# A change to a kernel

A Trainium2 kernel in raw Bass. Each change is traced through the code before it is run; then its result is given, and at the end why.

## The inputs

From the reference program:

~~~python
kernel_name = 'mk_decoder_postln_d1_seqx_r4_689a29'
~~~

The reference program's inputs, by name, type and shape:

~~~text
x: float32 [8, 256, 512]
fside_S2_0: float32 [256]
ctx_2048: float32 [8, 256, 512]
L0_attn_q1_w: float32 [512, 512]
L0_attn_k1_w: float32 [512, 512]
L0_attn_q2_w: float32 [512, 512]
L0_attn_k2_w: float32 [512, 512]
L0_attn_v_w: float32 [512, 512]
L0_attn_o_w: float32 [512, 512]
L0_attn_lambda_param: float32 [16]
L0_xattn_k: float32 [32, 512]
L0_ffn_w1: float32 [1365, 512]
L0_ffn_w3: float32 [1365, 512]
L0_ffn_w2: float32 [512, 1365]
~~~

## The kernel

This version passes the check below. Parts that the changes do not touch are left out, as marked.

~~~python
from contextlib import ExitStack
import numpy as np
import concourse.bass as bass
from concourse import mybir
F32 = mybir.dt.float32
F16 = mybir.dt.float16
I32 = mybir.dt.int32
ALU = mybir.AluOpType
ACT = mybir.ActivationFunctionType
AX = mybir.AxisListType.X
RMAX = bass.bass_isa.ReduceOp.max
RADD = bass.bass_isa.ReduceOp.add
ds = bass.ds
P = 128
B, S, D = 8, 256, 512
H, HD = 16, 32
KC = D // P
SB = S // P
PER_BLK = P // HD
NBLK = H // PER_BLK
FILTERS, CH = 32, 8
# ... lines 22 to 33 left out
def wait(eng, sem, value):
    if not (isinstance(value, int) and value <= 0):
        eng.wait_ge(sem, value)
def wait_alone(eng, sem, value, passed):
    if not (isinstance(value, int) and value <= 0):
        eng.wait_ge(sem, value)
        if not isinstance(value, int):
            eng.sem_inc(passed, 1)
class Chain:
    def __init__(self, eng, sem, base=0, passed=None):
        self.eng, self.sem, self.base, self.passed, self.n = eng, sem, base, passed, 0
    def then(self, ins):
        self.n += 1
        ins.then_inc(self.sem, 1)
        wait_alone(self.eng, self.sem, self.base + self.n, self.passed)
RSQRT_STEPS = 1 + 1 + 3 * 4
def rsqrt(chain, eng, out, var, tmp, which=slice(None)):
# ... lines 51 to 53 left out
    for _ in range(3):
# ... lines 55 to 58 left out
def prepare(nc, t, d):
    with ExitStack() as ctx:
        sb = lambda name, shape, dt: ctx.enter_context(nc.sbuf_tensor(name, shape, dt))
        sem = lambda name: ctx.enter_context(nc.semaphore(name))
# ... lines 63 to 67 left out
        lam = sb("lam", [P, H], F32)
# ... lines 69 to 82 left out
        def _(sp):
            sp.dma_start(filt[:], d["filt"]).then_inc(filt_loaded, 16)
            sp.dma_start(lam[:], d["lam"].rearrange("(o h) -> o h", o=1).broadcast_to([P, H])).then_inc(lam_loaded, 16)
# ... lines 86 to 95 left out
        def _(pool):
            pool.memset(t["ident"][:], 0.0).then_inc(ident_zero, 1)
            pool.wait_ge(ident_zero, 1)
            pool.affine_select(out=t["ident"][:], in_=t["ident"][:], compare_op=ALU.not_equal, fill=1.0, base=0,
# ... lines 100 to 104 left out
        def _(act):
# ... lines 106 to 108 left out
            for i in range(6):
                act.activation(t["w_hi"][:, i, :], w_stage[:, i, :], ACT.Copy, scale=t["scale"][:, CQ1 + i:CQ1 + i + 1]).then_inc(w_hi_ready, 1)
        @block.vector
        def _(dve):
            ch = Chain(dve, prep_chain)
            ch.then(dve.memset(part_max[:], 0.0))
            dve.wait_ge(filt_loaded, 16)
            ch.then(dve.tensor_reduce(part_max[0:FILTERS, CK:CK + 1], filt[:], AX, ALU.max, apply_absolute_value=True))
            dve.wait_ge(lam_loaded, 16)
            ch.then(dve.tensor_reduce(part_max[:, CLAM:CLAM + 1], lam[:], AX, ALU.max, apply_absolute_value=True))
            ch.then(dve.tensor_scalar(part_max[:, CLAM:CLAM + 1], part_max[:, CLAM:CLAM + 1], 1.0, None, ALU.add))
            for i in range(6):
                dve.wait_ge(w_loaded[i], 16)
                ch.then(dve.tensor_reduce(part_max[:, CQ1 + i:CQ1 + i + 1], w_stage[:, i, :], AX, ALU.max, apply_absolute_value=True))
            dve.wait_ge(x_loaded, 16)
            dve.tensor_reduce(part_max[:, CX:CX + 1], x_stage[:], AX, ALU.max, apply_absolute_value=True).then_inc(max_ready, 1)
            dve.wait_ge(all_max, 1)
            ch.then(dve.tensor_scalar(maxima[:], maxima[:], 1e-30, None, ALU.max))
            ch.then(dve.tensor_scalar(pow2[:].bitcast(I32), maxima[:].bitcast(I32), EXP_MASK, None, ALU.bitwise_and))
            ch.then(dve.reciprocal(t["scale"][:], pow2[:]))
            ch.then(dve.tensor_scalar(t["scale"][:, CX:CO + 1], t["scale"][:, CX:CO + 1], 4.0, None, ALU.mult))
            ch.then(dve.tensor_scalar(t["scale"][:, CK:CK + 1], t["scale"][:, CK:CK + 1], 8192.0, None, ALU.mult))
            ch.then(dve.tensor_scalar(t["scale"][:, CLAM:CLAM + 1], t["scale"][:, CLAM:CLAM + 1], 0.5, None, ALU.mult))
            ch.then(dve.reciprocal(t["unscale"][:], t["scale"][:]))
            un = t["unscale"]
            ch.then(dve.tensor_tensor(tmp[:, 0:1], un[:, CX:CX + 1], un[:, CX:CX + 1], ALU.mult))
            ch.then(dve.tensor_tensor(tmp[:, 2:3], un[:, CQ1:CQ1 + 1], un[:, CK1:CK1 + 1], ALU.mult))
            ch.then(dve.tensor_tensor(tmp[:, 3:4], un[:, CQ2:CQ2 + 1], un[:, CK2:CK2 + 1], ALU.mult))
            ch.then(dve.tensor_scalar(t["score_scale"][:], tmp[:, 2:4], tmp[:, 0:1], float(HD) ** -0.5, ALU.mult, ALU.mult))
            ch.then(dve.tensor_tensor(tmp[:, 1:2], un[:, CX:CX + 1], un[:, CLAM:CLAM + 1], ALU.mult))
            ch.then(dve.tensor_tensor(tmp[:, 2:3], un[:, CV:CV + 1], un[:, CO:CO + 1], ALU.mult))
            ch.then(dve.tensor_tensor(t["attn_unscale"][:], tmp[:, 1:2], tmp[:, 2:3], ALU.mult))
            ch.then(dve.memset(t["mix_factor"][:, :, 0], 1.0))
            ch.then(dve.tensor_scalar(t["mix_factor"][:, :, 0], t["mix_factor"][:, :, 0], t["scale"][:, CLAM:CLAM + 1], None, ALU.mult))
            ch.then(dve.tensor_scalar(t["mix_factor"][:, :, 1], lam[:], t["scale"][:, CLAM:CLAM + 1], -1.0, ALU.mult, ALU.mult))
            ch.then(dve.tensor_scalar(t["neg_score_scale"][:], t["score_scale"][:], -1.0, None, ALU.mult))
            dve.nop().then_inc(scaled, 1)
            dve.wait_ge(filt_hi_ready, 1)
            dve.scalar_tensor_tensor(out=filt_halves[:, 1, :], in0=filt[:], scalar=t["scale"][0:FILTERS, CK:CK + 1],
                                     in1=filt_halves[:, 0, :], op0=ALU.mult, op1=ALU.subtract).then_inc(filt_lo_ready, 1)
            for i in range(6):
# ... lines 150 to 158 stand in the diff
TOEP_FILTERS = 8
TOEP_PARTS = 3 * FILTERS // TOEP_FILTERS
PAIRS = 2 * NBLK
COPIES = PER_BLK * 3
def attention(nc, t, d):
    with ExitStack() as ctx:
        sb = lambda name, shape, dt: ctx.enter_context(nc.sbuf_tensor(name, shape, dt))
        sem = lambda name: ctx.enter_context(nc.semaphore(name))
        w_hi, w_lo, ident = t["w_hi"], t["w_lo"], t["ident"]
        w4 = lambda w, i: w[:, i, :].rearrange("p (c n) -> p c n", c=KC)
        xT = sb("xT", [P, 2, KC * S], F32)
        x_hi = sb("x_hi", [P, 2, KC * S], F16)
        x_lo = sb("x_lo", [P, 2, KC * S], F16)
        qk = sb("qk", [P, 2, 4, 2, S], F16)
        stack = sb("stack", [3 * HD, 2, NBLK, PER_BLK, 2, S], F16)
        v = sb("v", [P, 2, SB, D], F32)
        row_max = sb("row_max", [P, 2, 2, SB], F32)
        neg_bias = sb("neg_bias", [P, 2, 2, SB], F32)
        probs = sb("probs", [P, 4, 2, SB, S], F32)
        sums = sb("sums", [P, 4, 2, SB], F32)
# ... lines 179 to 185 stand in the diff
        x_rows = sb("x_rows", [P, SB, D], F32)
        resid = sb("resid", [P, SB, D], F32)
        stats = sb("stats", [P, SB, 6], F32)
        moments = sb("moments", [P, SB, 2], F32)
        rstd = sb("rstd", [P, SB], F32)
        nt = [sb(f"newton{k}", [P, SB], F32) for k in range(2)]
        y1 = sb("y1", [P, 2, SB, D], F32)
        w_chunk = sb("w_chunk", [P, 3, CHUNK], F32)
        ps_s = ctx.enter_context(nc.psum_tensor("ps_s", [P, 4, SB, S], F32))
        ps_t = ctx.enter_context(nc.psum_tensor("ps_t", [P, SB, S], F32))
        ps_o = ctx.enter_context(nc.psum_tensor("ps_o", [P, 512], F32))
        ps_p = ctx.enter_context(nc.psum_tensor("ps_p", [P, 2, S], F32))
        ps_g = ctx.enter_context(nc.psum_tensor("ps_g", [P, 512], F32))
        xT_loaded, rows_loaded, chunk_loaded, y1_stored = sem("xT_loaded"), sem("rows_loaded"), sem("chunk_loaded"), sem("y1_stored")
        chunk_summed = sem("chunk_summed")
        x_hi_ready, x_lo_ready = sem("x_hi_ready"), sem("x_lo_ready")
        qk_done, qk_hi, qk_lo, stacked = sem("qk_done"), sem("qk_hi"), sem("qk_lo"), sem("stacked")
        v_done, v_ready = sem("v_done"), sem("v_ready")
        scores_done, max_done, bias_ready, exp_done = sem("scores_done"), sem("max_done"), sem("bias_ready"), sem("exp_done")
        inv_done, coef_ready, scaled2_ready, mix_done = sem("inv_done"), sem("coef_ready"), sem("scaled2_ready"), sem("mix_done")
        tr_done, mixedT_ready, pv_done, o_hi_ready, o_lo_ready = (
            sem("tr_done"), sem("mixedT_ready"), sem("pv_done"), sem("o_hi_ready"), sem("o_lo_ready"))
        proj_done, resid_done, stats_done, moments_done = sem("proj_done"), sem("resid_done"), sem("stats_done"), sem("moments_done")
        rstd_chain, y1_ready, yT_done, yT_ready = sem("rstd_chain"), sem("y1_ready"), sem("yT_done"), sem("yT_ready")
        passed = sem("passed_attention")
        block = ctx.enter_context(nc.Block())
        PREPARE, FIRST, FULL, LAST, DRAIN = (
            dict(project=p, attend=a, close=c) for p, a, c in
            ((True, False, False), (True, True, False), (True, True, True), (False, True, True), (False, False, True)))
        def steps(eng, step):
            step(-1, 1, PREPARE, None)
            step(0, 0, FIRST, PREPARE)
            with eng.Fori(1, B - 2, 2) as b:
                step(b, 1, FULL, FIRST)
                step(b + 1, 0, FULL, FULL)
            step(B - 1, 1, LAST, FULL)
            step(B, 0, DRAIN, LAST)
        def lagging(b, par, slot, lag, now):
            if slot >= lag:
                return (b, slot - lag, par) if now["attend"] else None
            return (b - 1, slot - lag + H, 1 - par) if now["close"] else None
        @block.sync
        def _(sp):
            def step(b, par, now, before):
                n, m = b + 1, b - 1
                if now["project"]:
                    if before is None:
                        sp.dma_start(xT[:, 0, :], d["xT"][:, 0:KC * S]).then_inc(xT_loaded, 16)
                    wait_alone(sp, x_hi_ready, n, passed)
                    wait_alone(sp, x_lo_ready, n, passed)
                    wait_alone(sp, xT_loaded, 16 * (n + 1), passed)
                    sp.dma_start(xT[:, par, :], d["xT"][:, ds((n + 1) * (KC * S), KC * S)]).then_inc(xT_loaded, 16)
                    wait_alone(sp, chunk_summed, n * 3, passed)
                    sp.dma_start(w_chunk[:], d["wffn"][:, :, ds(n * CHUNK, CHUNK)]).then_inc(chunk_loaded, 16)
                for blk in range(NBLK):
                    if now["attend"] and blk == 2:
                        wait_alone(sp, resid_done, b * SB, passed)
                        sp.dma_start(x_rows[:].rearrange("p (o s) n -> p o s n", o=1),
                                     d["x"][ds(b, 1)].rearrange("o (s p) n -> p o s n", p=P)).then_inc(rows_loaded, 16)
                    if now["close"] and blk == 3:
                        wait_alone(sp, y1_ready, (m + 1) * SB, passed)
                        sp.dma_start(d["y1_rows"][ds(m, 1)].rearrange("o (s p) n -> p o s n", p=P),
                                     y1[:, 1 - par, :, :].rearrange("p (o s) n -> p o s n", o=1)).then_inc(y1_stored, 16)
                        wait_alone(sp, y1_stored, 16 * (m + 1), passed)
                    if now["project"]:
                        wait_alone(sp, qk_lo, n * PAIRS + 2 * blk + 2, passed)
                        if now["attend"]:
                            wait_alone(sp, scores_done, b * H + 4 * blk + 4, passed)
                        wait_alone(sp, stacked, (n * NBLK + blk) * COPIES * 16, passed)
                        for j in range(PER_BLK):
                            for row, halves in enumerate((slice(0, 3, 2), slice(0, 4, 3), slice(1, 3))):
                                sp.dma_start(stack[HD * row:HD * row + HD, :, blk, j, :, :],
                                             qk[HD * j:HD * j + HD, blk % 2, halves, :, :]).then_inc(stacked, 16)
# ... lines 259 to 277 stand in the diff
                    pe.wait_ge(x_lo_ready, n + 1)
                for slot in range(H):
                    if now["attend"]:
                        blk, j = slot // PER_BLK, slot % PER_BLK
                        if j == 0:
                            pe.wait_ge(stacked, (b * NBLK + blk + 1) * COPIES * 16)
                        wait(pe, exp_done, b * H + slot - 1)
                        for w in range(2):
                            for s in range(SB):
                                ins = pe.matmul(ps_s[:, 2 * (slot % 2) + w, s, :], stack[:, 0, blk, j, w, s * P:s * P + P],
                                                stack[:, 1, blk, j, w, :], start=True, stop=True)
                        ins.then_inc(scores_done, 1)
                    if now["project"] and slot % 2 == 0:
                        blk, w_at = slot // 4, slot % 4
                        wait(pe, qk_lo, n * PAIRS + slot // 2)
                        for i in range(2):
                            for c in range(KC):
                                for k, (w, x) in enumerate(((w_hi, x_hi), (w_hi, x_lo), (w_lo, x_hi))):
# ... lines 296 to 322 stand in the diff
                                                y1[:, 1 - par, s, (2 * k + c) * P:(2 * k + c + 1) * P], ident[:],
                                                start=True, stop=True, is_transpose=True, skip_group_check=True)
                        ins.then_inc(yT_done, 1)
                    if (at := lagging(b, par, slot, TR_LAG, now)) is not None:
                        q, h, _ = at
                        pe.wait_ge(mix_done, q * H + h + 1)
# ... lines 329 to 335 stand in the diff
                        q, h, qp = at
                        blk, j = h // PER_BLK, h % PER_BLK
                        if h == 0:
                            pe.wait_ge(v_ready, (q + 1) * SB)
                        if j == 0:
                            wait(pe, o_lo_ready, q * NBLK + blk)
                        pe.wait_ge(mixedT_ready, q * H + h + 1)
                        for kb in range(SB):
                            ins = pe.matmul(ps_o[HD * j:HD * j + HD, 0:S], v[:, qp, kb, h * HD:h * HD + HD], mixedT[:, h % 2, kb, :],
                                            start=(kb == 0), stop=(kb == SB - 1), skip_group_check=True)
                        if j == PER_BLK - 1:
                            ins.then_inc(pv_done, 1)
            steps(pe, step)
        @block.scalar
        def _(act):
            def load_scale(name, at):
                reg = act.alloc_register(name)
                act.reg_load(reg, at.bitcast(I32))
                return reg
            x_scale = load_scale("x_scale", t["scale"][0:1, CX:CX + 1])
            score_scale = [load_scale(f"score_scale{w}", t["score_scale"][0:1, w:w + 1]) for w in range(2)]
            def split_x(n, par):
                act.wait_ge(xT_loaded, (n + 1) * 16)
                wait(act, v_done, (n - 1) * SB)
                act.activation(x_hi[:, par, :], xT[:, par, :], ACT.Copy, scale=x_scale).then_inc(x_hi_ready, 1)
            def toeplitz(part):
                which, at = part % 3, part // 3 * TOEP_FILTERS
                if which < 2:
                    src, width, dst = d["filt_halves"], D, d["toeplitz"][at:at + TOEP_FILTERS, which]
                else:
                    src, width, dst = d["filt_whole"], NEAR, d["toeplitz_near"][at:at + TOEP_FILTERS]
                src = bass.AP(tensor=src.tensor, offset=(which % 2 * FILTERS + at) * (width + P) + P,
                              ap=[[width + P, TOEP_FILTERS], [-1, P], [1, width]])
                act.dma_start(dst, src).then_inc(t["toep_written"], 16)
            def step(b, par, now, before):
                n, m = b + 1, b - 1
                if before is None:
                    split_x(0, 0)
# ... lines 374 to 379 stand in the diff
                        for w in range(2):
                            for s in range(SB):
                                ins = act.activation(probs[:, slot % 4, w, s, :], ps_s[:, 2 * (slot % 2) + w, s, :], ACT.Exp,
                                                     bias=neg_bias[:, slot % 2, w, s:s + 1], scale=score_scale[w],
                                                     accum_out=sums[:, slot % 4, w, s:s + 1])
                        ins.then_inc(exp_done, 1)
                    if now["project"] and slot % 2 == 0:
                        blk, w = slot // 4, slot // 2 % 2
                        act.wait_ge(qk_done, n * PAIRS + slot // 2 + 1)
                        if w == 0:
                            wait(act, stacked, (n * NBLK + blk - 1) * COPIES * 16)
                        act.copy(qk[:, blk % 2, 0:4:2, w, :], ps_p[:]).then_inc(qk_hi, 1)
                    if (at := lagging(b, par, slot, TR_LAG, now)) is not None:
                        q, h, _ = at
                        act.wait_ge(tr_done, q * H + h + 1)
                        act.copy(mixedT[:, h % 2, :, :], ps_t[:]).then_inc(mixedT_ready, 1)
                    if (at := lagging(b, par, slot, PV_LAG, now)) is not None and at[1] % PER_BLK == PER_BLK - 1:
                        q, h, _ = at
                        blk = h // PER_BLK
                        act.wait_ge(pv_done, q * NBLK + blk + 1)
                        act.copy(o_hi[:, blk, :], ps_o[:, 0:S]).then_inc(o_hi_ready, 1)
                    if now["project"] and slot in V_SLOTS:
                        s = V_SLOTS.index(slot)
# ... lines 403 to 413 stand in the diff
            act.wait_ge(yT_ready, 2 * B)
        @block.gpsimd
        def _(pool):
            def step(b, par, now, before):
                m = b - 1
                for slot in range(H):
                    if (at := lagging(b, par, slot, COEF_LAG, now)) is not None:
                        q, h, _ = at
                        wait_alone(pool, coef_ready, q * H + h + 1, passed)
                        wait_alone(pool, mix_done, q * H + h - 1, passed)
                        pool.tensor_tensor(scaled2[:, h % 2], probs[:, h % 4, 1], coef[:, h % 4, 1].unsqueeze(2).broadcast_to([P, SB, S]),
                                           ALU.mult).then_inc(scaled2_ready, 1)
                    if now["close"] and slot == STATS_SLOTS[-1]:
                        wait_alone(pool, moments_done, (m + 1) * SB, passed)
                        rsqrt(Chain(pool, rstd_chain, m * RSQRT_STEPS, passed), pool, rstd[:], moments[:, :, 1], nt)
            steps(pool, step)
        @block.vector
        def _(dve):
            def split_x(n, par):
                dve.wait_ge(x_hi_ready, n + 1)
                wait(dve, v_done, (n - 1) * SB)
                dve.scalar_tensor_tensor(out=x_lo[:, par, :], in0=xT[:, par, :], scalar=t["scale"][:, CX:CX + 1],
                                         in1=x_hi[:, par, :], op0=ALU.mult, op1=ALU.subtract).then_inc(x_lo_ready, 1)
            def step(b, par, now, before):
                n, m = b + 1, b - 1
                if before is None:
                    split_x(0, 0)
                for slot in range(H):
                    if now["attend"]:
                        dve.wait_ge(scores_done, b * H + slot + 1)
                        if isinstance(b, int) and b * H + slot >= 2 or not isinstance(b, int):
                            dve.wait_ge(exp_done, b * H + slot - 1)
                        hp = slot % 2
                        dve.tensor_reduce(row_max[:, hp], ps_s[:, 2 * hp:2 * hp + 2], AX, ALU.max).then_inc(max_done, 1)
                    coefs = lagging(b, par, slot, COEF_LAG, now)
                    if coefs is not None:
                        q, h, _ = coefs
                        dve.wait_ge(exp_done, q * H + h + 1)
                        dve.reciprocal(inv[:, h % 4], sums[:, h % 4]).then_inc(inv_done, 1)
                    if now["attend"]:
                        dve.wait_ge(max_done, b * H + slot + 1)
                        dve.tensor_tensor(neg_bias[:, hp], row_max[:, hp], t["neg_score_scale"][:].unsqueeze(2).broadcast_to([P, 2, SB]),
                                          ALU.mult).then_inc(bias_ready, 1)
                    if coefs is not None:
                        q, h, _ = coefs
                        dve.wait_ge(inv_done, q * H + h + 1)
                        dve.tensor_tensor(coef[:, h % 4], inv[:, h % 4], t["mix_factor"][:, h, :].unsqueeze(2).broadcast_to([P, 2, SB]),
                                          ALU.mult).then_inc(coef_ready, 1)
                    if now["project"] and slot % 2 == 1:
                        blk, w = slot // 4, slot // 2 % 2
                        dve.wait_ge(qk_hi, n * PAIRS + slot // 2 + 1)
                        dve.tensor_tensor(qk[:, blk % 2, 1:4:2, w, :], ps_p[:], qk[:, blk % 2, 0:4:2, w, :], ALU.subtract).then_inc(qk_lo, 1)
# ... lines 466 to 474 stand in the diff
                        q, h, _ = at
                        blk = h // PER_BLK
                        dve.wait_ge(o_hi_ready, q * NBLK + blk + 1)
                        dve.tensor_tensor(o_lo[:, blk, :], ps_o[:, 0:S], o_hi[:, blk, :], ALU.subtract).then_inc(o_lo_ready, 1)
                    if now["close"] and slot in STATS_SLOTS:
                        s = STATS_SLOTS.index(slot)
                        dve.wait_ge(resid_done, m * SB + s + 1)
                        dve.bn_stats(stats[:, s, :], resid[:, s, :]).then_inc(stats_done, 1)
                    if now["close"] and slot in RESID_SLOTS:
                        s = RESID_SLOTS.index(slot)
                        dve.wait_ge(proj_done, m * SB + s + 1)
                        if s == 0:
                            dve.wait_ge(rows_loaded, (m + 1) * 16)
                            if isinstance(b, int):
                                wait(dve, y1_ready, m * SB)
                        dve.scalar_tensor_tensor(out=resid[:, s, :], in0=ps_g[:], scalar=t["attn_unscale"][:, 0:1],
                                                 in1=x_rows[:, s, :], op0=ALU.mult, op1=ALU.add).then_inc(resid_done, 1)
                    if now["project"] and slot in SUM_SLOTS:
                        k = SUM_SLOTS.index(slot)
                        dve.wait_ge(chunk_loaded, (n + 1) * 16)
                        dve.tensor_reduce(t["w_sums"][:, ds(n, 1), k:k + 1], w_chunk[:, k:k + 1, :].unsqueeze(1), AX, ALU.add,
                                          apply_absolute_value=True).then_inc(chunk_summed, 1)
                    if now["close"] and slot in STATS_SLOTS:
                        s = STATS_SLOTS.index(slot)
                        wait_alone(dve, stats_done, m * SB + s + 1, passed)
                        dve.bn_aggr(moments[:, s, :], stats[:, s, :]).then_inc(moments_done, 1)
                    if now["close"] and slot in Y1_SLOTS:
                        s = Y1_SLOTS.index(slot)
                        dve.wait_ge(rstd_chain, (m + 1) * RSQRT_STEPS)
                        if isinstance(b, int):
                            wait(dve, yT_done, (m - 1) * 2)
                            wait(dve, y1_stored, (m - 1) * 16)
                        dve.tensor_scalar(y1[:, 1 - par, s, :], resid[:, s, :], moments[:, s, 0:1], rstd[:, s:s + 1],
                                          ALU.subtract, ALU.mult).then_inc(y1_ready, 1)
                    if now["project"] and slot == SPLIT_SLOT:
                        split_x(n + 1, par)
            steps(dve, step)
            dve.wait_ge(y1_ready, B * SB)
FW = WCOLS // FILTERS
GROUPS = KC * B
def convolution(nc, t, d):
    with ExitStack() as ctx:
        sb = lambda name, shape, dt: ctx.enter_context(nc.sbuf_tensor(name, shape, dt))
        sem = lambda name: ctx.enter_context(nc.semaphore(name))
# ... lines 519 to 540 left out
        ps = ctx.enter_context(nc.psum_tensor("ps_conv", [P, 2, KC, 512], F32))
# ... lines 542 to 551 left out
        y1T = t["y1T"][:].rearrange("p c b s -> p (c b) s")
        conv_T = t["conv_T"]
        @block.sync
        def _(sp):
# ... lines 556 to 558 left out
            def load(h, par):
                wait_alone(sp, conv_done, (h - 1) * 2, passed)
                wait_alone(sp, toep_loaded, h * 32, passed)
                sp.dma_start(toep[:, par, :, :].unsqueeze(1), d["toeplitz"][ds(h, 1)].rearrange("o a p n -> p o a n")).then_inc(toep_loaded, 16)
                sp.dma_start(toep_near[:, par, :].unsqueeze(1), d["toeplitz_near"][ds(h, 1)].rearrange("o p n -> p o n")).then_inc(toep_loaded, 16)
                wait_alone(sp, ternary_done, (h - 1) * 3, passed)
                wait_alone(sp, part_loaded, h * 16, passed)
                sp.dma_start(w_part[:, par], d["wffn"][:, :, ds(h * FW, FW)]).then_inc(part_loaded, 16)
# ... lines 567 to 569 left out
        def _(pe):
            def conv(h, par):
                wait(pe, gated_done, (h - 1) * 2)
# ... lines 573 to 576 left out
                for k in range(2):
# ... lines 578 to 583 left out
                    for n, (lb, w, products, mb) in enumerate(terms):
                        if k == 0 and products is prod_lo:
                            pe.wait_ge(lo_ready, h + 1)
                        ins = pe.matmul(ps[:, par, lb, :], w, products[:, par, mb * B:mb * B + B].rearrange("p b i j -> p (b i j)"),
                                        start=all(x[0] != lb for x in terms[:n]), stop=all(x[0] != lb for x in terms[n + 1:]),
                                        skip_group_check=True)
                    ins.then_inc(conv_done, 1)
            filters(pe, conv)
        of_filter = lambda tile, h: tile[:, :, ds(h * CH, CH)]
        cut, whole = slice(0, CUT * B), slice(CUT * B, GROUPS)
        @block.scalar
        def _(act):
            def split(h, par):
                act.wait_ge(cut_ready, h + 1)
                wait(act, conv_done, (h - 1) * 2)
                act.copy(prod_hi[:, par], prod[:, par, cut]).then_inc(hi_ready, 1)
            filters(act, split)
        @block.gpsimd
        def _(pool):
# ... lines 603 to 615 left out
            def skip_rows(h, par):
                wait_alone(pool, vxs_done, h, passed)
                pool.tensor_tensor(vx[:], of_filter(y1T, h), of_filter(ctx_T, h), ALU.mult).then_inc(vx_done, 1)
                wait_alone(pool, vx_done, h + 1, passed)
                wait_alone(pool, u_done, h - 1, passed)
                pool.tensor_tensor(vxs[:, par], vx[:], skip[:, ds(h * CH, CH)].unsqueeze(1).broadcast_to([P, GROUPS, CH]),
                                   ALU.mult).then_inc(vxs_done, 1)
            def step(h, par):
                static = isinstance(h, int)
# ... lines 625 to 638 left out
        def _(dve):
# ... lines 640 to 651 left out
            for c in range(KC):
                ins = dve.tensor_scalar(ctx_T[:, c * B:c * B + B, :], ctx_T[:, c * B:c * B + B, :], tmp[:, 1:2], None, ALU.mult)
                ch.then(ins)
# ... lines 655 to 665 left out
            def product(h, par, groups, ready):
                n = groups.stop - groups.start
                at = (slice(None), groups, ds(h * CH, CH))
                dve.tensor_tensor(prod[:, par, groups], y1T[at].unsqueeze(3).broadcast_to([P, n, CH, CH]),
                                  ctx_T[at].unsqueeze(2).broadcast_to([P, n, CH, CH]), ALU.mult).then_inc(ready, 1)
            def product_cut(h, par):
                wait(dve, lo_ready, h - 1)
                product(h, par, cut, cut_ready)
            def product_whole(h, par):
                wait(dve, conv_done, (h - 1) * 2)
                product(h, par, whole, whole_ready)
            def row_sum(h, par):
                dve.wait_ge(half_done, h + 1)
                wait(dve, out_done, h)
# ... lines 680 to 684 left out
            def skip_sum(h, par):
                dve.wait_ge(vxs_done, h + 1)
                wait(dve, skip_done, h - 1)
                dve.tensor_reduce(u[:, par], vxs[:, par], AX, ALU.add).then_inc(u_done, 1)
            def step(h, par):
                static = isinstance(h, int)
                wait(dve, half_done, h - 1)
                half = GROUPS // 2
                for k in range(2):
                    dve.wait_ge(conv_done, h * 2 + k + 1)
                    dve.tensor_tensor(gated[:, par, k * half:(k + 1) * half], ps[:, par, 2 * k:2 * k + 2, :].rearrange("p c (b i j) -> p (c b) i j", b=B, i=CH),
                                      ctx_T[:, k * half:(k + 1) * half, ds(h * CH, CH)].unsqueeze(3).broadcast_to([P, half, CH, CH]),
# ... lines 697 to 702 left out
                for k in range(3):
                    if isinstance(h, int) and h > 0 or not isinstance(h, int):
                        dve.wait_ge(ternary_done, (h - 1) * 3 + k + 1)
                    dve.tensor_scalar(below[:, k, :], w_part[:, par, k, :], limit[:, 1, k:k + 1], None, ALU.is_lt).then_inc(below_done, 1)
                for k in range(3):
                    dve.wait_ge(below_done, h * 3 + k + 1)
                    dve.scalar_tensor_tensor(out=t["ternary"][:, k, ds(h * FW, FW)], in0=w_part[:, par, k, :], scalar=limit[:, 0, k:k + 1],
# ... lines 710 to 734 left out
def feed_forward(nc, t, d):
    with ExitStack() as ctx:
        sb = lambda name, shape, dt: ctx.enter_context(nc.sbuf_tensor(name, shape, dt))
        sem = lambda name: ctx.enter_context(nc.semaphore(name))
        ident = t["ident"]
# ... lines 740 to 757 left out
        ps_f = ctx.enter_context(nc.psum_tensor("ps_f", [P, 2, 512], F32))
        ps_h = ctx.enter_context(nc.psum_tensor("ps_h", [P, 4, 2, S], F32))
        ps_y = ctx.enter_context(nc.psum_tensor("ps_y", [P, SB, D], F32))
        conv_loaded, y1_loaded, stored = sem("conv_loaded"), sem("y1_loaded"), sem("stored")
        scal_chain, scal_ready = sem("scal_chain"), sem("scal_ready")
        back_done, resid_done, stats_done, moments_done = sem("back_done"), sem("resid2_done"), sem("stats2_done"), sem("moments2_done")
# ... lines 764 to 784 left out
        def _(sp):
            def store(m, par):
                wait_alone(sp, out_ready, (m + 1) * SB, passed)
                sp.dma_start(d["out"][ds(m, 1)].rearrange("o (s p) n -> p o s n", p=P),
                             out[:, par, :, :].rearrange("p (o s) n -> p o s n", o=1)).then_inc(stored, 16)
                wait_alone(sp, stored, (m + 1) * 16, passed)
            def step(b, par, front, main, finish):
                if front:
                    n = b + 1
                    wait_alone(sp, back_done, (n - 1) * SB, passed)
                    wait_alone(sp, resid_done, (n - 1) * SB, passed)
                    wait_alone(sp, conv_loaded, n * 16, passed)
                    sp.dma_start(conv_b[:, 1 - par].unsqueeze(2), conv_T[:, :, ds(n, 1), :]).then_inc(conv_loaded, 16)
                    wait_alone(sp, y1_loaded, n * 16, passed)
                    sp.dma_start(y1[:, 1 - par].rearrange("p (o s) n -> p o s n", o=1),
                                 d["y1_rows"][ds(n, 1)].rearrange("o (s p) n -> p o s n", p=P)).then_inc(y1_loaded, 16)
# ... lines 801 to 804 left out
        def _(pe):
            def back(n, par):
                pe.wait_ge(conv_loaded, (n + 1) * 16)
                for s in range(SB):
                    wait(pe, y2_lo_ready, n * 2)
                    for c in range(KC):
                        ins = pe.matmul(ps_f[:, s, c * P:c * P + P], conv_b[:, par, c, s * P:s * P + P], ident[:],
                                        start=True, stop=True, is_transpose=True, skip_group_check=True)
                    ins.then_inc(back_done, 1)
            def y2_transposes(n, par):
                pe.wait_ge(y2_ready, (n + 1) * SB)
                for k in range(2):
                    for c in range(2):
                        for s in range(SB):
                            ins = pe.matmul(ps_f[:, k, c * S + s * P:c * S + s * P + P], y2[:, par, s, (2 * k + c) * P:(2 * k + c + 1) * P],
                                            ident[:], start=True, stop=True, is_transpose=True, skip_group_check=True)
                    ins.then_inc(y2T_done, 1)
            def hidden(b, par, c):
                wait(pe, g_ready, b * HC + c - 3)
                for k in range(2):
                    for kc in range(KC):
                        for half, x in enumerate((y2_hi, y2_lo)):
                            ins = pe.matmul(ps_h[:, c % 4, k, :], w13[:, k, kc, c * P:c * P + P], x[:, par, kc, :],
                                            start=(kc == 0 and half == 0), stop=(kc == KC - 1 and half == 1), skip_group_check=True)
                ins.then_inc(h_done, 1)
            def down(b, par, c):
                pe.wait_ge(g_lo_ready, b * HC + c + 1)
                if c == 0:
                    wait(pe, resid3_done, b * SB)
                for s in range(SB):
                    for half, x in enumerate((g_hi, g_lo)):
                        ins = pe.matmul(ps_y[:, s, :], x[:, c % 4, s * P:s * P + P], w2[:, c, :],
                                        start=(c == 0 and half == 0), stop=(c == HC - 1 and half == 1), skip_group_check=True)
                    if c == HC - 1:
                        ins.then_inc(y_done, 1)
            def step(b, par, front, main, finish):
                if not main:
                    if front:
                        back(b + 1, 1 - par)
# ... lines 844 to 846 left out
                for c in range(HC + OUT_LAG):
                    if c < HC:
                        hidden(b, par, c)
                    if c == BACK_AT and front:
                        back(b + 1, 1 - par)
# ... lines 852 to 857 left out
        def _(act):
# ... lines 859 to 861 left out
            def y2_split(n, par):
                for k in range(2):
                    act.wait_ge(y2T_done, n * 2 + k + 1)
                    if k == 0:
                        wait(act, h_done, (n - 1) * HC)
                    act.activation(y2_hi[:, par, 2 * k:2 * k + 2, :], ps_f[:, k, :].rearrange("p (c s) -> p c s", c=2), ACT.Copy,
                                   scale=Y2_SCALE).then_inc(y2_hi_ready, 1)
            def step(b, par, front, main, finish):
# ... lines 870 to 873 left out
                for c in range(HC + 1):
                    if c < HC:
                        u = b * HC + c
                        act.wait_ge(h_done, u + 1)
                        wait(act, h1_ready, u - 1)
                        act.activation(th[:, c % 2, :], ps_h[:, c % 4, 0, :], ACT.Tanh, scale=tanh_scale).then_inc(th_ready, 1)
                    if c >= 1:
                        u = b * HC + c - 1
                        act.wait_ge(g_ready, u + 1)
                        act.copy(g_hi[:, (c - 1) % 4, :], g[:, (c - 1) % 2, :]).then_inc(g_hi_ready, 1)
# ... lines 884 to 887 left out
        def _(pool):
# ... lines 889 to 898 left out
        def _(dve):
# ... lines 900 to 905 left out
            def resid2_of(n, par, s):
                dve.wait_ge(y1_loaded, (n + 1) * 16)
                dve.wait_ge(back_done, n * SB + s + 1)
                dve.scalar_tensor_tensor(out=resid[:, s, :], in0=ps_f[:, s, :], scalar=t["conv_unscale"][:, 0:1], in1=y1[:, par, s, :],
                                         op0=ALU.mult, op1=ALU.add).then_inc(resid_done, 1)
            def stats2_of(n, s):
                dve.wait_ge(resid_done, n * SB + s + 1)
# ... lines 913 to 929 left out
            def out_of(m, par):
                dve.wait_ge(rstd_chain, (m + 3) * RSQRT_STEPS)
                if not isinstance(m, int) or m >= 2:
# ... lines 933 to 936 left out
            def around(b, par, front, finish, c):
                n, m = b + 1, b - 1
                if finish:
# ... lines 940 to 942 left out
                    if c in STATS3_AT:
                        stats3_of(m, STATS3_AT.index(c))
                if front:
                    if c in STATS_AT:
                        stats2_of(n, STATS_AT.index(c))
                    if c in RESID_AT:
                        resid2_of(n, 1 - par, RESID_AT.index(c))
# ... lines 950 to 978 left out
def build(nc, d):
    t = {}
    with ExitStack() as ctx:
        def keep(scope, name, shape, dt=F32):
            t[name] = scope.enter_context(nc.sbuf_tensor(name, shape, dt))
        keep(ctx, "ident", [P, P])
# ... lines 985 to 990 left out
        keep(ctx, "mix_factor", [P, H, 2])
        keep(ctx, "w_sums", [P, B, 3])
        keep(ctx, "w_mean", [P, 3])
        keep(ctx, "y1T", [P, KC, B, S])
        t["toep_written"] = ctx.enter_context(nc.semaphore("toep_written"))
        with ExitStack() as first:
            keep(first, "w_hi", [P, 6, KC * D], F16)
            keep(first, "w_lo", [P, 6, KC * D], F16)
# ... lines 999 to 1004 left out
def kernel(x, fside_S2_0, ctx_2048, L0_attn_q1_w, L0_attn_k1_w, L0_attn_q2_w, L0_attn_k2_w, L0_attn_v_w, L0_attn_o_w,
# ... lines 1006 to 1015 left out
    pad = lambda a, n, axis: np.concatenate([a, np.zeros([n - s if i == axis else s for i, s in enumerate(a.shape)], a.dtype)], axis=axis)
# ... lines 1017 to 1024 left out
    d = {k: nc.dram_tensor(f"in_{k}", a.shape, mybir.dt.from_np(a.dtype), kind="ExternalInput").ap() for k, a in arrays.items()}
    d["out"] = nc.dram_tensor("out_y", (B, S, D), F32, kind="ExternalOutput").ap()
    d["y1_rows"] = nc.dram_tensor("y1_rows", (B, S, D), F32, kind="Internal").ap()
    d["filt_halves"] = nc.dram_tensor("filt_halves_dram", (2, FILTERS, D + P), F16, kind="Internal").ap()
    d["filt_whole"] = nc.dram_tensor("filt_whole_dram", (FILTERS, NEAR + P), F32, kind="Internal").ap()
    d["toeplitz_near"] = nc.dram_tensor("toeplitz_near", (FILTERS, P, NEAR), F32, kind="Internal").ap()
    d["toeplitz"] = nc.dram_tensor("toeplitz", (FILTERS, 2, P, D), F16, kind="Internal").ap()
# ... lines 1032 to 1034 left out
~~~

## The check

Each version is built for the chip and then run in the instruction-level simulator with its race detector on. The run must end, and the outputs must be finite and agree with the reference within bounds. A version can fail by a data race, a semaphore race, a deadlock, NaN or inf, wrong values, a read of memory that it has not written, or a refusal by the build. The simulator fills memory that was never written with NaN and refuses most reads of bytes that still belong to an earlier tile.

## Change 1, to the kernel above

~~~diff
--- before.py
+++ after.py
@@ -150,9 +150,11 @@
                 dve.wait_ge(w_hi_ready, i + 1)
                 dve.scalar_tensor_tensor(out=t["w_lo"][:, i, :], in0=w_stage[:, i, :], scalar=t["scale"][:, CQ1 + i:CQ1 + i + 1],
                                          in1=t["w_hi"][:, i, :], op0=ALU.mult, op1=ALU.subtract).then_inc(w_lo_ready, 1)
-COEF_LAG, MIX_LAG, TR_LAG, PV_LAG, O_LO_LAG = 1, 2, 3, 4, 5
-O_SLOTS, RESID_SLOTS, STATS_SLOTS, Y1_SLOTS, YT_SLOTS = (5, 7), (6, 8), (7, 9), (11, 12), (13, 15)
-V_SLOTS = (9, 11)
+COEF_LAG, MIX_LAG, TR_LAG, PV_LAG, O_LO_LAG = 1, 2, 4, 5, 5
+OTHER = {1: ("v", 0, (0, 1)), 3: ("v", 0, (2, 3)), 5: ("o", 0, (0, 1, 2, 3)), 7: ("o", 1, (0, 1, 2, 3)),
+         9: ("v", 1, (0, 1)), 11: ("v", 1, (2, 3)), 13: ("yT", 0, (0,)), 15: ("yT", 1, (0,))}
+V_SLOTS, YT_SLOTS = (4, 11), (13, 15)
+RESID_SLOTS, STATS_SLOTS, Y1_SLOTS = (6, 8), (7, 9), (11, 12)
 SUM_SLOTS = (3, 5, 13)
 SPLIT_SLOT = 14
 CHUNK = WCOLS // B
@@ -179,7 +181,7 @@
         inv = sb("inv", [P, 4, 2, SB], F32)
         coef = sb("coef", [P, 4, 2, SB], F32)
         scaled2 = sb("scaled2", [P, 2, SB, S], F32)
-        mixed = sb("mixed", [P, 2, SB, S], F32)
+        mixed = sb("mixed", [P, 4, SB, S], F32)
         mixedT = sb("mixedT", [P, 2, SB, S], F32)
         o_hi = sb("o_hi", [P, NBLK, S], F16)
         o_lo = sb("o_lo", [P, NBLK, S], F16)
@@ -259,19 +261,15 @@
             steps(sp, step)
         @block.tensor
         def _(pe):
-            def freed(b, now, kind, k):
-                n, m = b + 1, b - 1
-                if k == 1:
-                    s, value = {"o": (resid_done, m * SB + 1), "v": (v_ready, n * SB + 1), "yT": (yT_ready, m * 2 + 1)}[kind]
-                elif kind == "o":
-                    s, value = yT_ready, m * 2
-                elif kind == "v" and now["close"]:
-                    s, value = resid_done, (m + 1) * SB
-                elif now["project"]:
-                    s, value = v_ready, (n + (kind == "yT")) * SB
-                else:
-                    s, value = resid_done, (m + 1) * SB
-                wait(pe, s, value)
+            def freed(b, now, before, kind, k):
+                uses = lambda active, back: list(dict.fromkeys((kd, kk, back) for kd, kk, _ in OTHER.values()
+                                                               if active["project" if kd == "v" else "close"]))
+                earlier = (uses(before, 1) if before else []) + uses(now, 0)
+                at = earlier.index((kind, k, 0))
+                if at > 0 and (isinstance(b, int) or earlier[at - 1] != ("yT", 1, 1)):
+                    kd, kk, back = earlier[at - 1]
+                    s, per, batch = {"v": (v_ready, SB, 1), "o": (resid_done, SB, -1), "yT": (yT_ready, 2, -1)}[kd]
+                    wait(pe, s, (b + (batch - back)) * per + kk + 1)
             def step(b, par, now, before):
                 n, m = b + 1, b - 1
                 if now["project"]:
@@ -296,27 +294,27 @@
                                     ins = pe.matmul(ps_p[:, i, :], w4(w, w_at + i)[:, c, blk * P:blk * P + P],
                                                     x[:, 1 - par, c * S:c * S + S], start=(c == 0 and k == 0), stop=(c == KC - 1 and k == 2))
                         ins.then_inc(qk_done, 1)
-                    if now["project"] and slot in V_SLOTS:
-                        s = V_SLOTS.index(slot)
-                        freed(b, now, "v", s)
-                        for c in range(KC):
-                            for k, (x, w) in enumerate(((x_hi, w_hi), (x_lo, w_hi), (x_hi, w_lo))):
-                                ins = pe.matmul(ps_g[:], x[:, 1 - par, c * S + s * P:c * S + s * P + P], w4(w, 4)[:, c, :],
-                                                start=(c == 0 and k == 0), stop=(c == KC - 1 and k == 2))
-                        ins.then_inc(v_done, 1)
-                    if now["close"] and slot in O_SLOTS:
-                        s = O_SLOTS.index(slot)
+                    kind, k, parts = OTHER.get(slot, (None, None, None))
+                    if kind == "v" and now["project"]:
+                        if parts[0] == 0:
+                            freed(b, now, before, "v", k)
+                        for c in parts:
+                            for i, (x, w) in enumerate(((x_hi, w_hi), (x_lo, w_hi), (x_hi, w_lo))):
+                                ins = pe.matmul(ps_g[:], x[:, 1 - par, c * S + k * P:c * S + k * P + P], w4(w, 4)[:, c, :],
+                                                start=(c == 0 and i == 0), stop=(c == KC - 1 and i == 2), skip_group_check=True)
+                        if parts[-1] == KC - 1:
+                            ins.then_inc(v_done, 1)
+                    if kind == "o" and now["close"]:
                         pe.wait_ge(o_lo_ready, (m + 1) * NBLK)
-                        freed(b, now, "o", s)
-                        for c in range(KC):
-                            for k, (o, w) in enumerate(((o_hi, w_hi), (o_lo, w_hi), (o_hi, w_lo))):
-                                ins = pe.matmul(ps_g[:], o[:, c, s * P:s * P + P], w4(w, 5)[:, c, :],
-                                                start=(c == 0 and k == 0), stop=(c == KC - 1 and k == 2))
+                        freed(b, now, before, "o", k)
+                        for c in parts:
+                            for i, (o, w) in enumerate(((o_hi, w_hi), (o_lo, w_hi), (o_hi, w_lo))):
+                                ins = pe.matmul(ps_g[:], o[:, c, k * P:k * P + P], w4(w, 5)[:, c, :],
+                                                start=(c == 0 and i == 0), stop=(c == KC - 1 and i == 2))
                         ins.then_inc(proj_done, 1)
-                    if now["close"] and slot in YT_SLOTS:
-                        k = YT_SLOTS.index(slot)
+                    if kind == "yT" and now["close"]:
                         pe.wait_ge(y1_ready, (m + 1) * SB)
-                        freed(b, now, "yT", k)
+                        freed(b, now, before, "yT", k)
                         for c in range(2):
                             for s in range(SB):
                                 ins = pe.matmul(ps_g[:, c * S + s * P:c * S + s * P + P],
@@ -329,7 +327,7 @@
                         wait(pe, mixedT_ready, q * H + h)
                         for kb in range(SB):
                             for s in range(SB):
-                                ins = pe.matmul(ps_t[:, kb, s * P:s * P + P], mixed[:, h % 2, s, kb * P:kb * P + P], ident[:],
+                                ins = pe.matmul(ps_t[:, kb, s * P:s * P + P], mixed[:, h % 4, s, kb * P:kb * P + P], ident[:],
                                                 start=True, stop=True, is_transpose=True, skip_group_check=True)
                         ins.then_inc(tr_done, 1)
                     if (at := lagging(b, par, slot, PV_LAG, now)) is not None:
@@ -374,6 +372,11 @@
                 for slot in range(H):
                     if before == PREPARE and slot < TOEP_PARTS:
                         toeplitz(slot)
+                    if now["close"] and slot in YT_SLOTS:
+                        k = YT_SLOTS.index(slot)
+                        act.wait_ge(yT_done, m * 2 + k + 1)
+                        act.copy(t["y1T"][:, 2 * k:2 * k + 2, ds(m, 1), :],
+                                 ps_g[:].rearrange("p (c o s) -> p c o s", c=2, o=1)).then_inc(yT_ready, 1)
                     if now["attend"]:
                         act.wait_ge(bias_ready, b * H + slot + 1)
                         wait(act, mix_done, b * H + slot - 3)
@@ -403,11 +406,6 @@
                         act.wait_ge(v_done, n * SB + s + 1)
                         wait(act, pv_done, (n - 1) * NBLK)
                         act.copy(v[:, 1 - par, s, :], ps_g[:]).then_inc(v_ready, 1)
-                    if now["close"] and slot in YT_SLOTS:
-                        k = YT_SLOTS.index(slot)
-                        act.wait_ge(yT_done, m * 2 + k + 1)
-                        act.copy(t["y1T"][:, 2 * k:2 * k + 2, ds(m, 1), :],
-                                 ps_g[:].rearrange("p (c o s) -> p c o s", c=2, o=1)).then_inc(yT_ready, 1)
                     if now["project"] and slot == SPLIT_SLOT:
                         split_x(n + 1, par)
             steps(act, step)
@@ -466,9 +464,9 @@
                     if (at := lagging(b, par, slot, MIX_LAG, now)) is not None:
                         q, h, _ = at
                         dve.wait_ge(scaled2_ready, q * H + h + 1)
-                        wait(dve, tr_done, q * H + h - 1)
+                        wait(dve, tr_done, q * H + h - 3)
                         for s in range(SB):
-                            ins = dve.scalar_tensor_tensor(out=mixed[:, h % 2, s, :], in0=probs[:, h % 4, 0, s, :], scalar=coef[:, h % 4, 0, s:s + 1],
+                            ins = dve.scalar_tensor_tensor(out=mixed[:, h % 4, s, :], in0=probs[:, h % 4, 0, s, :], scalar=coef[:, h % 4, 0, s:s + 1],
                                                            in1=scaled2[:, h % 2, s, :], op0=ALU.mult, op1=ALU.add)
                         ins.then_inc(mix_done, 1)
                     if (at := lagging(b, par, slot, O_LO_LAG, now)) is not None and at[1] % PER_BLK == PER_BLK - 1:
~~~

### Trace

1. Hunks in order.
 - Constants: `TR_LAG` 3→4 and `PV_LAG` 4→5. A new `OTHER` table places the `ps_g` users on the tensor queue, `O_SLOTS` goes, and `V_SLOTS` becomes (4, 11).
 - `mixed` grows from 2 to 4 buffers.
 - `freed` is rewritten; it chooses the wait on `v_ready`, `resid_done` or `yT_ready` before a `ps_g` write.
 - The tensor projections follow `OTHER`: v is split into two halves per row block, with `skip_group_check=True`.
 - The transpose reads `mixed[:, h % 4]`.
 - The scalar queue does the yT copy at the top of a slot instead of near its end.
 - The vector queue writes `mixed[:, h % 4]` after `tr_done` at `q*H + h - 3`.

2. Order of `ps_g` users in a FULL step: v0 (slots 1, 3), o0 (5), o1 (7), v1 (9, 11), yT0 (13), yT1 (15). The `uses` list drops duplicates, giving v0, o0, o1, v1, yT0, yT1. With `b` and m = b-1, n = b+1 the waits come out as:
 - o0: `v_ready` ≥ (b+1)·2+1, the copy of v0.
 - o1: `resid_done` ≥ 2m+1.
 - v1: `resid_done` ≥ 2m+2.
 - yT0: `v_ready` ≥ 2n+2.
 - yT1: `yT_ready` ≥ 2m+1.

 Each names the reader of the previous contents.

3. Edge steps.
 - PREPARE, b=-1: v0 is index 0 and has no wait; v1 waits `v_ready` ≥ 1.
 - FIRST, b=0: v0 follows ("v",1,1), so `v_ready` ≥ 2; v1 waits ≥ 3.
 - LAST, b=7: the list before it ends in ("yT",1,1), so o0 waits `yT_ready` ≥ (7-2)·2+2 = 12. Batches 0..5 give 12 by then. yT0 follows o1: `resid_done` ≥ 14.
 - DRAIN, b=8: o0 waits `yT_ready` ≥ 14, from batches 0..6.

 All are exact.

4. Loop, first body step: `step(b, 1, FULL, FIRST)`. `before` is FIRST on every trip, so v0 waits only `v_ready` ≥ 2b+2. At b=1 the value 4 is right, as step 0 had no yT. At b=3 the real predecessor is yT1 of step 2, read by the scalar engine at its slot 15. The second body step skips its wait outright through `earlier[at - 1] != ("yT", 1, 1)`. Does the v0 matmul overwrite `ps_g`, or collide in its bank, while that copy reads?

 Slot 1 of the tensor queue first runs `wait(pe, exp_done, b * H + slot - 1)`, that is `exp_done` ≥ 16b, before the v matmul. The 16b-th increment is the exp of slot 15 in step b-1. The moved hunk puts the yT copy ahead of that exp on the scalar queue. The Trainium skill's PSUM page says the ScalarE queue is strict FIFO. The same coverage carries the exp itself: four activations, with only the last `ins.then_inc(exp_done, 1)`. So the copy has ended before v0 starts. At the old position, after the exp, this would not hold; the move and the skipped wait go together. Closed.

5. Does the early yT copy make a cycle? Scalar slot 13 waits `yT_done` 2m+1 before exp 13.
 - Tensor slot 13 needs `exp_done` ≥ 16b+12 for its scores, met by exp 11 at scalar slot 11. Then it needs `y1_ready` from vector slots 11 and 12, and `v_ready` from scalar slot 11.
 - Vector slot 12 needs exp 11 (scalar slot 11), score 12, and `rstd_chain` from the pool's slot 9, which follows `moments_done` of vector slot 9.

 None needs scalar slot 13. At slot 15: the scores need exp 13, yT1 needs the yT0 copy of scalar slot 13, and tensor slot 14 needs `qk_lo` from vector slot 13, which needs `qk_hi` from scalar slot 12. Transpose of head 10 at slot 14 needs `mixedT_ready` through head 9, copied at scalar slot 13. No cycle.

6. Scalar slot 4 copies v0. It waits `v_done` 2n+1 (tensor slot 3) and `pv_done` ≥ b·NBLK. The last PV of batch b-1, head 15, now falls at tensor slot 4, since 4-5+16 = 15. Is scalar slot 4 holding something that PV needs? That PV needs `mixedT_ready` of head 15, copied at scalar slot 3. The transpose of head 0 ahead of it needs mix 0 of vector slot 2 and the same `mixedT_ready`. The scalar mixedT copy of head 0 and o_hi of block 3 precede the v copy, and both get their signals from tensor slot 4. It proceeds. `v[:, 1 - par]` was last read by that PV, so the `pv_done` wait also protects it. At b=0 the value is 0 and is skipped rightly, with no earlier batch.

7. o0 at tensor slot 5 needs `o_lo_ready` ≥ (m+1)·4. o_lo block 3 comes at vector slot 4 (`O_LO_LAG` 5), after o_hi at scalar slot 4, after PV 15 at tensor slot 4. All precede slot 5. Rewriting o_hi block 0 for batch b comes at scalar slot 8, after PV head 3 on tensor slot 8, which is behind o1 at slot 7. The skill's TensorE page says matmuls start and end in program order, so `pv_done` covers the projection's reads.

8. `ps_o`: head 4 at tensor slot 9 waits `o_lo_ready` 4q+1, produced at vector slot 8. Head 12 falls at slot 1 of the next step, and needs o_lo block 2 from vector slot 0. Consistent across the step border; in FIRST, `lagging` returns None for the early slots because `close` is false.

9. `mixed`: head h reuses the buffer of head h-4, whose transpose is count q·16+h-3, as written. Reader and writer both use `h % 4`. At vector slot t the mix of head t-2 needs the transpose of head t-6, at tensor slot t-2: no cycle. `mixedT[:, h % 2]`: the copy of h follows the transpose at slot h+4, while PV of h-2 ran at h+3 on the same in-order queue. `ps_t` keeps its wait on `mixedT_ready`.

10. The v group now stays open between slots 1 and 3, with scores, qk and transposes between its halves. Can their `start=True` clear its bits? `ps_s` takes 8 KiB (four banks), and `ps_t`, `ps_o`, `ps_p`, `ps_g` 2 KiB each, eight banks in all. Each tensor keeps to its own; `ps_g` has no other user between. `start` is only at c=0,i=0 and `stop` at c=3,i=2, with `v_done` only after the second half. Accumulation holds.

11. `x_hi` and `x_lo` for v are reused at slot 14 one step later, behind `v_done` ≥ n·SB, and both queues have passed later qk signals. Unaffected by the split.

12. Space: `mixed` adds 2·2·256·4 = 4096 bytes per partition. The printed attention buffers apart from `w_chunk` (118,784 plus small ones), the two weight halves (49,152), `y1T` (32,768) and `ident` (512) make 201,216 plus about 1 KiB. `w_chunk` is 12·CHUNK bytes, and `WCOLS` is left out. Against about 208 KiB (212,992) there remain about 10 KiB for it, so the total cannot be formed. This remains a small risk.

13. Weighing. The riskiest access is v0 in the loop overwriting `ps_g` without a wait on `yT_ready`; the slot-1 `exp_done` wait together with the moved copy closes it. Counts, buffers and cycles close; only the unseen `WCOLS` leaves doubt. The forecast is a pass.

Verdict before the run: it passes the check (chance of passing: 86 in 100).

### Result

The version passed the check.

## Why change 1 passed

A near version failed with a data race:

~~~text
PsumBankConflict: PSUM bank conflict (core 0): PE WRITE(ps_g) and the earlier Activation READ(ps_g) both use PSUM bank 7, partitions 0-31, and nothing orders them: the earlier instruction is Activation instruction #315 and engine PE is only synchronized with Activation instructions through #314.
Prior Instruction I-3628 : ACT TensorCopy out=[dt.float32@y1T_set:R[Activation_tmp_3633][[8192, 128], [2048, 2], [1, 256]]] in=[dt.float32@ps_g_set:[[512, 128], [1, 512]]]  update:S[yT_ready]++1
[cut]
~~~

From that version to this one:

~~~diff
--- before.py
+++ after.py
@@ -267,5 +267,5 @@
                 earlier = (uses(before, 1) if before else []) + uses(now, 0)
                 at = earlier.index((kind, k, 0))
-                if at > 0:
+                if at > 0 and (isinstance(b, int) or earlier[at - 1] != ("yT", 1, 1)):
                     kd, kk, back = earlier[at - 1]
                     s, per, batch = {"v": (v_ready, SB, 1), "o": (resid_done, SB, -1), "yT": (yT_ready, 2, -1)}[kd]
@@ -373,4 +373,9 @@
                     if before == PREPARE and slot < TOEP_PARTS:
                         toeplitz(slot)
+                    if now["close"] and slot in YT_SLOTS:
+                        k = YT_SLOTS.index(slot)
+                        act.wait_ge(yT_done, m * 2 + k + 1)
+                        act.copy(t["y1T"][:, 2 * k:2 * k + 2, ds(m, 1), :],
+                                 ps_g[:].rearrange("p (c o s) -> p c o s", c=2, o=1)).then_inc(yT_ready, 1)
                     if now["attend"]:
                         act.wait_ge(bias_ready, b * H + slot + 1)
@@ -402,9 +407,4 @@
                         wait(act, pv_done, (n - 1) * NBLK)
                         act.copy(v[:, 1 - par, s, :], ps_g[:]).then_inc(v_ready, 1)
-                    if now["close"] and slot in YT_SLOTS:
-                        k = YT_SLOTS.index(slot)
-                        act.wait_ge(yT_done, m * 2 + k + 1)
-                        act.copy(t["y1T"][:, 2 * k:2 * k + 2, ds(m, 1), :],
-                                 ps_g[:].rearrange("p (c o s) -> p c o s", c=2, o=1)).then_inc(yT_ready, 1)
                     if now["project"] and slot == SPLIT_SLOT:
                         split_x(n + 1, par)
~~~

The weakest place is the first v product of a loop step. `step(b, 1, FULL, FIRST)` fixes `before` as FIRST on every trip, so `freed` waits only on `v_ready`. From b=3 the real predecessor in `ps_g` is the second yT block, read by `act.copy(t["y1T"]...` at scalar slot 15. The second body step now skips its `yT_ready` wait too.

The passing version puts that copy before the exp of slot 15. The tensor queue runs `wait(pe, exp_done, b * H + slot - 1)` at slot 1, value 16b, ahead of the v product. That count is reached only by slot 15's exp, behind the copy on the scalar queue, which the PSUM page calls strict FIFO. The `mixedT_ready` wait at tensor slot 0 gives the same cover: head 11 is copied at scalar slot 15, after the yT copy.

In the near version the yT copy stood last. The message names the `y1T` copy as #315 and says PE is synchronized only through #314. By the code #314 is likely head 11's mixedT copy, and the PE write likely the first body step's v product on a later trip. The rule comes from the message: a write and a read by two engines in one bank and the same partitions (here bank 7, partitions 0-31) must be ordered. The pass is the simulator's; no chip run is shown.

The trace in hindsight. The forecast was right. Step 4 decided it: it found that `before` is FIRST on every trip, that the second body step skips its wait, and that the moved copy with the `exp_done` value 16b closes both. It also said the old position would not hold, which the near version's message bears out. It left out the further cover from `mixedT_ready` at tensor slot 0.

Step 12 rested on the left-out `WCOLS`; its printed sum recounts to 201,216 bytes, and the pass settles that the build finds room.

To carry over. When a loop body is traced once with a fixed `before`, check the first body step's buffer wait on later trips. If another semaphore stands in for it, check that the reader sits ahead of that semaphore's increment on its own queue.
